# A change to a kernel

A Trainium2 kernel in raw Bass. Each change is traced through the code before it is run; then its result is given, and at the end why.

## The inputs

From the reference program:

~~~python
kernel_name = 'mk_seq_preln_d1_jaxref_r4_b1bb38'
~~~

The reference program's inputs, by name, type and shape:

~~~text
L0_attn_q_x: float32 [4, 2048, 256]
L0_attn_ln1_w: float32 [256]
L0_attn_ln1_b: float32 [256]
L0_attn_wq: float32 [256, 256]
L0_attn_bq: float32 [256]
L0_attn_wk: float32 [256, 256]
L0_attn_bk: float32 [256]
L0_attn_wv: float32 [256, 256]
L0_attn_bv: float32 [256]
L0_attn_wo: float32 [256, 256]
L0_attn_bo: float32 [256]
L0_attn_ln2_w: float32 [256]
L0_attn_ln2_b: float32 [256]
L0_attn_fc_w: float32 [256, 1024]
L0_attn_fc_b: float32 [1024]
L0_attn_proj_w: float32 [1024, 256]
L0_attn_proj_b: float32 [256]
L0_ffn_gate_w: float32 [8, 256]
L0_ffn_gate_b: float32 [8]
L0_ffn_expert_w: float32 [8, 256, 256]
L0_ffn_expert_b: float32 [8, 256]
~~~

## The kernel

This version passes the check below. Parts that the changes do not touch are left out, as marked.

~~~python
import numpy as np
from contextlib import ExitStack
import concourse.bass as bass
from concourse import mybir
BATCH, SEQ, D = 4, 2048, 256
H, HD = 16, 16
MLP = 4 * D
E = 8
TOP = 2
P = 128
NC = D // P
NM = MLP // P
T = 512
SUB = T // P
TILES = BATCH * SEQ // T
PER_BATCH = SEQ // T
RING = 4
XRING = 4
X2RING = 2
SLOTS = 4
NQ = 4
QT = T // NQ
TB = 4
TA = 2 * TB
GG = QT // TA
RG = 4
ROUNDS = GG // RG
K_PARTS, Q_PARTS = (0, 1, 0), (0, 0, 1)
KP = HD * len(K_PARTS)
TERMS = tuple(zip(K_PARTS, Q_PARTS))
EPS = 1e-5
DEN_EPS = 1e-6
LAG = {"L": 0, "DS": 0, "D1": 0, "X": 0, "D2": 0, "QK": 1, "VL": 1, "VT": 1, "B0": 1, "B9": 1, "Y": 2, "N": 2, "A2": 2, "R": 2,
       "H": 2, "J7": 3, "JA": 3, "XS": 4, "J2": 4, "Z": 4, "E": 4, "F1": 7, "F3": 7, "FX": 7, "XL": 7, "F2": 7}
FULL = ["L", "XS", "M1", "J2", "Y", "M2", "DS", "M3", "Z", "D1", "M4", "VL", "XL", "QK", "X", "E", "J7", "F1", "N", "D2", "A2", "F3",
        "FX", "R", "VT", "F2", "B0", "H", "B9", "JA"]
HEAD = ["L", "XS", "M1", "J2", "Y", "M2", "DS", "M3", "Z", "D1", "M4", "VL", "XL", "QK", "E", "X", "J7", "G", "N", "D2", "F1", "A2",
        "F3", "FX", "R", "VT", "F2", "B0", "H", "B9", "JA"]
def of_round(r):
    return "BC" if r[0] == "M" else r[0], int(r[1]) - 1
def rounds(name):
    out = {}
    for r in range(ROUNDS):
        c, b = {
            "pq_full0": (1, 0), "pq_free0": (1, 0), "pq_full1": (1, 0), "pq_free1": (1, 0), "rest_ready": (2, 0),
            "pt_free0": (0, r % 2 == 0), "pt_free1": (0, r % 2 == 1), "am_used": (0, 1),
            "ps_full0": (0, 2 * (r < ROUNDS - 1)), "ps_free0": (0, 2 * (r < ROUNDS - 1)),
            "ps_full1": (0, 2 * (r < ROUNDS - 1)), "ps_free1": (0, 2 * (r < ROUNDS - 1)),
            "nd_out": (0, 16 * (r == ROUNDS - 1)), "num_in": (0, 48 * (r == ROUNDS - 1)),
        }[name]
        out.update({f"B{r + 1}": int(b), f"C{r + 1}": c, f"M{r + 1}": int(b) + c})
    return out
INC = {
    "pt_full0": {"P": 1, "X": 1, "D2": 1, "VT": 1, "H": 1, "F2": 1, "G": 1},
    "pt_free0": {"P": 1, "X": 1, "D2": 1, "VT": 1, "H": 1, "F2": 1, "G": 1, **rounds("pt_free0")},
    "pt_full1": {"X": 1, "D2": 1, "VT": 1, "H": 1, "F2": 1},
    "pt_free1": {"X": 1, "D2": 1, "VT": 1, "H": 1, "F2": 1, **rounds("pt_free1")},
    "pq_full0": {"D2": 1, "F1": 1, "F3": 1, **rounds("pq_full0")},
    "pq_free0": {"D2": 1, "F1": 1, "F3": 1, **rounds("pq_free0")},
    "pq_full1": {"D2": 1, "F1": 1, "F3": 1, **rounds("pq_full1")},
    "pq_free1": {"D2": 1, "F1": 1, "F3": 1, **rounds("pq_free1")},
    "am_used": rounds("am_used"),
    "ps_full0": {"B0": 1, "B9": 1, "D2": 1, "A2": 1, "E": 1, "VT": 1, **rounds("ps_full0")},
    "ps_free0": {"B0": 1, "B9": 1, "D2": 1, "A2": 1, "E": 1, "VT": 1, **rounds("ps_free0")},
    "ps_full1": {"B0": 1, "B9": 1, "D2": 1, "A2": 1, "E": 1, "VT": 1, **rounds("ps_full1")},
    "ps_free1": {"B0": 1, "B9": 1, "D2": 1, "A2": 1, "E": 1, "VT": 1, **rounds("ps_free1")},
    "pj_full0": {"J7": 1}, "pj_free0": {"JA": 1}, "pj_full1": {"J7": 1}, "pj_free1": {"JA": 1},
    "x_in": {"L": 16},
    "x2_out": {"XS": 16}, "x2_in": {"XL": 16},
    "var_ready": {"DS": 1, "A2": 1}, "rstd_ready": {"DS": 1, "A2": 1},
    "varz_ready": {"J2": 1}, "rstdz_ready": {"J2": 1},
    "xhat_ready": {"D1": 1},
    "f_ready": {"D2": 2 * NC}, "hi_ready": {"D2": 2 * NC}, "lo_ready": {"D2": 2 * NC},
    "q_out": {"D2": 32}, "k_out": {"D2": 32}, "v_out": {"D2": 16},
    "q_in": {"QK": 96}, "k_in": {"QK": 96}, "v_in": {"VL": 16 * NQ},
    "nd_out": rounds("nd_out"), "num_in": rounds("num_in"),
    "attnT_ready": {"N": 1},
# ... lines 78 to 89 left out
class Place:
    def __init__(self, stage, i, base, rates):
        self.stage, self.i, self.base, self.rates = stage, i, base, rates
        self.t = i - LAG[stage] if stage in LAG else None
    def at(self, name, more=0):
        value = self.base.get(name, 0) + more
        for index, rate in self.rates:
            if rate.get(name, 0):
                value = index * rate[name] + value
        return value
def total(stages):
    out = {}
    for name, by in INC.items():
        out[name] = sum(by.get(s, 0) for s in stages)
    return out
def plus(a, b, times=1):
    return {k: a.get(k, 0) + times * b.get(k, 0) for k in INC}
def walk(eng, run):
    base = total(["P"])
    def stages(names, i, rates):
        nonlocal base
        for s in names:
            run(Place(s, i, base, rates))
            base = plus(base, total([s]))
    def loop(lo, hi, names):
        nonlocal base
        rate = total(names)
        at = base
        with eng.Fori(0, hi - lo) as k:
            stages(names, k + lo, [(k, rate)])
        base = plus(at, rate, hi - lo)
    first = ["L", "DS", "D1", "X", "D2"]
    second = ["QK", "VL", "VT", "B0", "B9"]
    late = ["XS", "J2", "Z", "E"]
    last = ["XL", "F1", "F3", "FX", "F2"]
    def without(names, *out):
        return [s for s in names if s not in out]
    stages(["L", "DS", "D1", "X", "D2"], 0, [])
    stages(["L", "DS", "D1", "VL", "QK", "X", "D2", "WS", "VT", "B0", "B9"], 1, [])
    stages([s.replace("M", "B") for s in without(FULL, "J7", "JA", *late, *last)], 2, [])
    stages(without(FULL, *late, *last), 3, [])
    loop(4, 7, without(FULL, *last))
    at, rate, head = base, total(FULL), total(HEAD)
    epoch = plus(head, rate, PER_BATCH - 1)
    with eng.Fori(0, 2) as e:
        stages(HEAD, e * PER_BATCH + 7, [(e, epoch)])
        with eng.Fori(0, PER_BATCH - 1) as k:
            stages(FULL, e * PER_BATCH + k + 8, [(e, epoch), (k, rate)])
# ... lines 138 to 144 left out
def build(nc, x, wqkv, wo, fcw, pjw, gw, ew, eb, cols, rows, ident_d, mask_d, out):
    f32 = mybir.dt.float32
    f32r = mybir.dt.float32r
    ALU = mybir.AluOpType
    ACT = mybir.ActivationFunctionType
    AX = mybir.AxisListType.X
    ctx = ExitStack()
    with ctx:
        def sb(name, shape, dt=f32):
            return ctx.enter_context(nc.sbuf_tensor(name, shape, dt))
        def sem(name):
            return ctx.enter_context(nc.semaphore(name))
        w_qkv = sb("w_qkv", [P, 3, NC, D])
# ... lines 158 to 163 left out
        NCOL = 4 * NC + 3 * NC + NM
        col = sb("col", [P, NCOL])
        ln1w, ln1b, ln2w, ln2b = (col[:, NC * n:NC * (n + 1)] for n in range(4))
        b_qkv = col[:, 8:8 + 3 * NC]
        b_fc = col[:, 8 + 3 * NC:8 + 3 * NC + NM]
        row = sb("row", [P, 2 * D + 2 * E])
        ident = sb("ident", [P, P])
        mask = sb("mask", [P, P])
        mhalf = sb("mhalf", [P, 2 * SUB])
        x_sb = sb("x_sb", [P, XRING, SUB, D])
# ... lines 174 to 176 left out
        w_fc32 = zT[:, 2:4].rearrange("p r c t -> p (r c t)").rearrange("p (c m) -> p c m", c=NC)
# ... lines 178 to 204 left out
        vb = sb("vb", [P, NQ * GG, 2 * HD])
# ... lines 206 to 209 left out
        vd = ot
# ... lines 211 to 223 left out
        choice_i = ctx.enter_context(nc.sbuf_tensor("choice_i", [P, 4], mybir.dt.int32))
        pt = [ctx.enter_context(nc.psum_tensor(f"pt{n}", [P, 512], f32)) for n in range(2)]
        pq = [ctx.enter_context(nc.psum_tensor(f"pq{n}", [P, 512], f32)) for n in range(2)]
        ps = [ctx.enter_context(nc.psum_tensor(f"ps{n}", [P, 512], f32)) for n in range(2)]
        pj = [ctx.enter_context(nc.psum_tensor(f"pj{n}", [P, 512], f32)) for n in range(2)]
        qk_dram = [nc.dram_tensor(f"scratch_{n}", (2, 2, 2, D, QT), f32, kind="Internal").ap() for n in "qk"]
        x2_dram = nc.dram_tensor("scratch_x2", (TILES, P, SUB, D), f32, kind="Internal").ap()
        v_dram = nc.dram_tensor("scratch_v", (D, T), f32, kind="Internal").ap()
        nd_dram = nc.dram_tensor("scratch_nd", (NQ, 2 * HD, H, QT), f32, kind="Internal").ap()
        S = {name: sem(name) for name in INC}
        w_in = [sem(f"w_in{n}") for n in range(9)]
        fold_done = sem("fold_done")
        const_done = sem("const_done")
        split_done = sem("split_done")
        x_t = x.rearrange("(n s p) d -> n p s d", s=SUB, p=P)
        out_t = out.rearrange("(n s p) d -> n p s d", s=SUB, p=P)
        block = ctx.enter_context(nc.Block())
        held = sem("held")
        def waiter(eng, own=False):
            def wait(name, value):
                if not isinstance(value, int) or value > 0:
                    eng.wait_ge(S[name], value)
                    if own and not isinstance(value, int):
                        eng.sem_inc(held, 1)
            return wait
        def qk_bank(j):
            return (ps[j], f"ps_full{j}") if j < NC else (pt[j - NC], f"pt_full{j - NC}")
        def vt_bank(u):
            return (pt[u], f"pt_full{u}") if u < 2 else (ps[u - 2], f"ps_full{u - 2}")
        def more_chosen(eng):
            return eng.value_load(choice_i[0:1, TOP:TOP + 1], min_val=0, max_val=1)
        @block.sync
        def _(sp):
            wait = waiter(sp, own=True)
            for n, (dst, src) in enumerate([
                (ident[:, :], ident_d), (col[:, :], cols), (w_qkv[:, :, :, :], wqkv), (row[:, :], rows),
                (mask[:, :], mask_d), (w_fc32, fcw), (w_o32, wo), (w_pj32, pjw),
                (w_g[:, :, :], gw),
            ]):
                sp.dma_start(dst, src).then_inc(w_in[n], 16)
            def run(p):
                at = p.at
                if p.stage == "L":
                    for u in range(2):
                        wait(f"pj_free{u}", at(f"pj_free{u}"))
                    sp.dma_start(x_sb[:, p.t % XRING], x_t[p.t]).then_inc(S["x_in"], 16)
                if p.stage == "XS":
                    for u in range(2):
                        wait(f"pj_free{u}", at(f"pj_free{u}"))
                    sp.dma_start(x2_dram[p.t], x2_sb[:, p.t % X2RING]).then_inc(S["x2_out"], 16)
                if p.stage == "XL":
                    wait("x2_out", at("x2_out"))
                    wait("out_stored", at("out_stored"))
                    sp.dma_start(out_sb[:, :, :], x2_dram[p.t]).then_inc(S["x2_in"], 16)
                if p.stage == "D2":
                    for n, c in enumerate("qk"):
# ... lines 280 to 283 left out
                                         hidden[:, NC * n + m].bitcast(f32).rearrange("p w (f t) -> p (w f) t", f=NQ)
                                         ).then_inc(S[f"{c}_out"], 16)
                if p.stage == "VL":
                    wait("v_out", at("v_out"))
                    wait("nd_out", at("nd_out"))
                    if isinstance(p.t, int) and p.t == 0:
                        sp.wait_ge(const_done, 4)
                    for j in range(NQ):
                        src = v_dram.rearrange("(h d) (j t) -> j d h t", d=HD, j=NQ)
                        sp.dma_start(vd[32 * j:32 * j + HD], src[j]).then_inc(S["v_in"], 16)
                if p.stage == "QK":
                    for b in range(2):
                        wait(f"ps_full{b}", at(f"ps_full{b}"))
                    for n, c, dst, parts in ((0, "q", qd, Q_PARTS), (1, "k", kd, K_PARTS)):
                        wait(f"{c}_out", at(f"{c}_out"))
                        for hf in range(2):
                            for r, w in enumerate(parts):
                                lo = 64 * hf + HD * r
                                sp.dma_start(dst[lo:lo + HD].bitcast(f32),
                                             qk_dram[n][w, hf].rearrange("q (d h) t -> d q (h t)", h=H)
                                             ).then_inc(S[f"{c}_in"], 16)
                if p.stage in ("B4", "M4"):
                    wait("pt_free0", at("pt_free0"))
                    wait("pt_free1", at("pt_free1", 1))
                    sp.dma_start(nd_dram.rearrange("j e h t -> (j e) (h t)"), ot[:, :, :].rearrange("p h t -> p (h t)")
                                 ).then_inc(S["nd_out"], 16)
                    wait("attnT_ready", at("attnT_ready"))
                    wait("nd_out", at("nd_out", 16))
                    for c, dst in ((0, num[:, 0]), (1, num[:, 1]), (2, den)):
                        src = nd_dram[:, P // H * c:P // H * (c + 1)].rearrange("j e h t -> (e h) j t")
                        sp.dma_start(dst.rearrange("p (j t) -> p j t", j=NQ), src).then_inc(S["num_in"], 16)
                if p.stage == "FX":
                    wait("choice_ready", at("choice_ready"))
                    more = more_chosen(sp)
                    with sp.If(more > 0):
                        with sp.Fori(0, E) as e:
                            sp.wait_ge(S["x_sum"], at("x_sum", 2 * e))
                            sp.sem_inc(held, 1)
                            sp.dma_start(w_x, ew[:, e]).then_inc(S["xw_in"], 16)
                            sp.dma_start(b_e[:, TOP], eb[:, e]).then_inc(S["xw_in"], 16)
                    with sp.Else():
                        sp.sem_inc(S["xw_in"], 32 * E)
                if p.stage == "F2":
                    for u in range(2):
                        wait(f"pt_free{u}", at(f"pt_free{u}", 1))
                    sp.dma_start(out_t[p.t], out_sb[:, :, :]).then_inc(S["out_stored"], 16)
            walk(sp, run)
            sp.wait_ge(S["out_stored"], 16 * (TILES + 1))
        @block.gpsimd
        def _(pool):
            wait = waiter(pool)
            nc.gpsimd.memset(mhalf[:, :], -0.5).then_inc(const_done, 1)
            nc.gpsimd.memset(vd[:, :, :], 0.0).then_inc(const_done, 1)
            nc.gpsimd.memset(vb[:, :, :], 1.0).then_inc(const_done, 1)
            nc.gpsimd.memset(held_act[:, :], 0.0).then_inc(const_done, 1)
            nc.gpsimd.memset(zero[:, :], 0.0).then_inc(const_done, 1)
            for j in range(NQ):
                nc.gpsimd.memset(den_eps[32 * j:32 * (j + 1)], DEN_EPS).then_inc(const_done, 1)
                pool.wait_ge(const_done, 6 + 2 * j)
                nc.gpsimd.memset(den_eps[32 * j:32 * j + HD], 0.0).then_inc(const_done, 1)
            pool.wait_ge(const_done, 5 + 2 * NQ)
            pool.wait_ge(w_in[3], 16)
            pool.sem_inc(S["s_ready"], 1)
            pool.sem_inc(S["acc_ready"], 1)
            pool.sem_inc(S["out_stored"], 16)
            for name in ("x_mm", "x_ge", "x_sum"):
                pool.sem_inc(S[name], 1)
            pool.sem_inc(S["xw_in"], 16)
            pool.sem_inc(S["chosen_in"], 16)
            def rows_of(lo):
                return row[:, lo:lo + D].unsqueeze(1).broadcast_to([P, SUB, D])
            def run(p):
                at = p.at
                if p.stage == "DS":
                    wait("var_ready", at("var_ready", 1))
                    nc.gpsimd.tensor_tensor(rs1[:, p.t % RING], var2[:, :, :],
                                            mhalf[:, :].rearrange("p (a s) -> p a s", a=2), ALU.pow).then_inc(S["rstd_ready"], 1)
                if p.stage == "Y":
                    wait("y_ready", at("y_ready", 1))
                    nc.gpsimd.tensor_tensor(x1[:, :, :], x1[:, :, :], rows_of(0), ALU.add).then_inc(S["yb_ready"], 1)
                    slot = x_sb[:, p.t % XRING]
                    nc.gpsimd.tensor_tensor(slot, slot, rows_of(D), ALU.add).then_inc(S["pool_chain"], 1)
                if p.stage == "A2":
                    slot = x_sb[:, p.t % XRING]
                    wait("var_ready", at("var_ready", 1))
                    nc.gpsimd.tensor_tensor(rs[:, :], var2[:, 0], mhalf[:, 0:SUB], ALU.pow).then_inc(S["rstd_ready"], 1)
                    for b in range(2):
                        wait(f"ps_free{b}", at(f"ps_free{b}", 1))
                    wait("pool_chain", at("pool_chain"))
                    pool.sem_inc(held, 1)
                    nc.gpsimd.tensor_tensor(slot, slot, x1[:, :, :], ALU.add).then_inc(S["s_ready"], 1)
                if p.stage == "J2":
                    wait("varz_ready", at("varz_ready", 1))
                    nc.gpsimd.tensor_tensor(rsz[:, :], varz[:, :], mhalf[:, 0:SUB], ALU.pow).then_inc(S["rstdz_ready"], 1)
            walk(pool, run)
        @block.scalar
        def _(act):
            wait = waiter(act)
            act.wait_ge(fold_done, 1)
            act.wait_ge(const_done, 5 + 2 * NQ)
            def run(p):
                at = p.at
                if p.stage == "X":
                    wait("rest_ready", at("rest_ready"))
                    wait("acc_ready", at("acc_ready"))
                    for c in range(NC):
                        wait(f"pt_full{c}", at(f"pt_full{c}", 1))
                        nc.scalar.activation(xhT[:, c], pt[c][:, :], ACT.Identity).then_inc(S[f"pt_free{c}"], 1)
                if p.stage == "D2":
                    nc.scalar.activation(held_act[:, 1:2], held_act[:, 0:1], ACT.Exp)
                    wait("acc_ready", at("acc_ready"))
                    wait("v_out", at("v_out"))
                    for m in range(NC):
                        wait(f"pq_full{m}", at(f"pq_full{m}", 1))
                        nc.scalar.activation(feat_v[:, m], pq[m][:, :], ACT.Identity,
                                             bias=b_qkv[:, 2 * NC + m:2 * NC + m + 1]).then_inc(S[f"pq_free{m}"], 1)
                    wait("v_in", at("v_in"))
                    for m in range(NC):
                        wait(f"pq_free{m}", at(f"pq_free{m}", 1))
                    act.dma_start(v_dram.rearrange("(c p) t -> p c t", p=P), feat_v[:, :, :]).then_inc(S["v_out"], 16)
                    wait("am_used", at("am_used"))
                    def rounded(j):
                        wait("f_ready", at("f_ready", j + 1))
                        src = (fq, fk)[j // NC][:, j % NC]
                        nc.scalar.activation(hidden[:, j, 0], src, ACT.Identity).then_inc(S["hi_ready"], 1)
                    for j in range(2 * NC):
                        bank, full = qk_bank(j)
                        wait(full, at(full, 1))
                        wait("f_ready", at("f_ready", max(j - 1, 0)))
                        nc.scalar.activation(expb[:, j % 2], bank[:, :], ACT.Exp, bias=b_qkv[:, j:j + 1])
                        nc.scalar.activation(relub[:, j % 2], bank[:, :], ACT.Relu,
                                             bias=b_qkv[:, j:j + 1]).then_inc(S[full.replace("full", "free")], 1)
                        if j:
                            rounded(j - 1)
                    rounded(2 * NC - 1)
                if p.stage == "VT":
                    for u in range(4):
                        bank, full = vt_bank(u)
                        wait(full, at(full, 1))
                        src = bank[:, :].rearrange("p (g j e) -> p j g e", g=4, j=NQ)[:, :, :, 0:HD]
                        dst = vb[:, :, :].rearrange("p (j g) e -> p j g e", j=NQ)[:, :, 4 * u:4 * u + 4, 0:HD]
                        nc.scalar.activation(dst, src, ACT.Identity).then_inc(S[full.replace("full", "free")], 1)
                if p.stage == "H":
                    for c in range(NC):
                        wait(f"pt_full{c}", at(f"pt_full{c}", 1))
                        nc.scalar.activation(hT[:, 0, c], pt[c][:, :], ACT.Identity).then_inc(S["h_round"], 1)
                if p.stage[0] in "BCM" and p.stage not in ("B0", "B9"):
                    parts, r = of_round(p.stage)
                    for u in range(2):
                        if "C" in parts:
                            m = 2 * r + u
                            wait(f"pq_full{u}", at(f"pq_full{u}", 1))
                            if m == 0:
                                wait("acc_ready", at("acc_ready"))
                                wait("q_out", at("q_out"))
                                wait("k_out", at("k_out"))
                            wait("rest_ready", at("rest_ready", u - 1 if r else 0))
                            nc.scalar.activation(gelub[:, u], pq[u][:, :], ACT.Gelu, bias=b_fc[:, m:m + 1])
                            nc.scalar.activation(hidden[:, m % SLOTS, 0], pq[u][:, :], ACT.Gelu,
                                                 bias=b_fc[:, m:m + 1]).then_inc(S[f"pq_free{u}"], 1)
                        if "B" in parts and u == 0:
                            wait("am_used", at("am_used", 1))
                            dst = ot[:, :, :].rearrange("p h (a g) -> p g (h a)", g=GG)
                            src = pt[r % 2][:, :].rearrange("p (g a) -> p g a", g=RG)
                            nc.scalar.activation(dst[:, RG * r:RG * (r + 1)], src, ACT.Identity,
                                                 bias=den_eps[:, :]).then_inc(S[f"pt_free{r % 2}"], 1)
                if p.stage == "E":
                    for c in range(NC):
                        wait(f"ps_full{c}", at(f"ps_full{c}", 1))
                        nc.scalar.activation(zT[:, p.t % RING, c], ps[c][:, :], ACT.Identity,
                                             accum_out=pooled[:, c, bass.ds(p.t % RING, 1)]).then_inc(S[f"ps_free{c}"], 1)
# ... lines 455 to 484 left out
                                act.wait_ge(S["x_mm"], at("x_mm", 2 * e + m + 1))
                                nc.scalar.activation(ge[:, m], pq[m][:, :], ACT.Gelu,
                                                     bias=b_e[:, TOP, m:m + 1]).then_inc(S["x_ge"], 1)
                    with act.Else():
                        act.sem_inc(S["x_ge"], 2 * E)
            walk(act, run)
        @block.vector
        def _(dve):
            wait = waiter(dve)
            dve.wait_ge(w_in[1], 16)
            dve.wait_ge(S["pt_full0"], 1)
            nc.vector.tensor_tensor(col[:, 8:8 + 3 * NC + NM], col[:, 8:8 + 3 * NC + NM],
                                    pt[0][:, 0:3 * NC + NM], ALU.add).then_inc(S["pt_free0"], 1)
            for n in range(3):
                for c in range(NC):
                    nc.vector.tensor_scalar(w_qkv[:, n, c], w_qkv[:, n, c], ln1w[:, c:c + 1], None, ALU.mult)
            for c in range(NC):
                last = nc.vector.tensor_scalar(w_fc32[:, c], w_fc32[:, c], ln2w[:, c:c + 1], None, ALU.mult)
            last.then_inc(fold_done, 1)
            dve.wait_ge(w_in[3], 16)
            dve.wait_ge(w_in[4], 16)
            dve.wait_ge(const_done, 4)
            def run(p):
                at = p.at
                links = [0]
                def link(ins):
                    links[0] += 1
                    ins.then_inc(S["dve_chain"], 1)
                    wait("dve_chain", at("dve_chain", links[0]))
                def transposed():
                    wait("pt_full0", at("pt_full0"))
                    wait("pt_full1", at("pt_full1"))
                def hold():
                    nc.vector.memset(held_at[:, :], 0.0)
                def stats(src, into):
                    hold()
                    for s in range(SUB):
                        last = nc.vector.bn_stats(stat[:, s], src[:, s])
                    link(last)
                    hold()
                    for s in range(SUB):
                        last = nc.vector.bn_aggr(into[:, s], stat[:, s])
                    link(last)
                def normed(dst, src, mean, rstd):
                    for s in range(SUB):
                        last = nc.vector.tensor_scalar(dst[:, s], src[:, s], mean(s), rstd(s), ALU.subtract, ALU.mult)
                    return last
                if p.stage in ("DS", "D1", "Y"):
                    slot = p.t % XRING
                    m1 = mv1[:, p.t % RING]
                    r1 = rs1[:, p.t % RING]
                if p.stage == "DS":
                    wait("x_in", at("x_in"))
                    stats(x_sb[:, slot], mv)
                    nc.vector.tensor_copy(m1, mv[:, :, :])
                    nc.vector.tensor_scalar(var2[:, 0], mv[:, :, 1], 1.0 + EPS, EPS * EPS, ALU.mult, ALU.add)
                    nc.vector.tensor_scalar(var2[:, 1], mv[:, :, 1], EPS, None, ALU.add).then_inc(S["var_ready"], 1)
                if p.stage == "D1":
                    wait("rstd_ready", at("rstd_ready"))
                    transposed()
                    wait("lo_ready", at("lo_ready"))
                    normed(xhat, x_sb[:, slot], lambda s: m1[:, s, 0:1], lambda s: r1[:, 0, s:s + 1]).then_inc(S["xhat_ready"], 1)
                if p.stage == "WS":
                    dve.wait_ge(fold_done, 1)
                    dve.wait_ge(w_in[6], 16)
                    dve.wait_ge(w_in[7], 16)
                    for n, (w, w32) in enumerate(((w_o, w_o32), (w_fc, w_fc32), (w_pj, w_pj32))):
                        nc.vector.tensor_copy(w[:, 0], w32).then_inc(split_done, 1)
                        dve.wait_ge(split_done, 2 * n + 1)
                        nc.vector.tensor_tensor(w[:, 1], w32, w[:, 0].bitcast(f32), ALU.subtract).then_inc(split_done, 1)
                if p.stage == "D2":
                    def rest(j):
                        wait("hi_ready", at("hi_ready", j + 1))
                        src = (fq, fk)[j // NC][:, j % NC]
                        nc.vector.tensor_tensor(hidden[:, j, 1], src, hidden[:, j, 0].bitcast(f32),
                                                ALU.subtract).then_inc(S["lo_ready"], 1)
                    for j in range(2 * NC):
                        _, full = qk_bank(j)
                        free = full.replace("full", "free")
                        wait(free, at(free, 1))
                        nc.vector.scalar_tensor_tensor((fq, fk)[j // NC][:, j % NC], expb[:, j % 2], 1.0, relub[:, j % 2],
                                                       ALU.min, ALU.add).then_inc(S["f_ready"], 1)
                        if j:
                            rest(j - 1)
                    rest(2 * NC - 1)
                def masked(h, k):
                    for b in range(2):
                        wait(f"ps_full{b}", at(f"ps_full{b}", k))
                        nc.vector.tensor_tensor(am[:, 2 * b + h].rearrange("p (g n) -> p g n", n=P),
                                                ps[b][:, :].rearrange("p (g n) -> p g n", n=P),
                                                mask[:, :].unsqueeze(1).broadcast_to([P, RG, P]),
                                                ALU.mult).then_inc(S[f"ps_free{b}"], 1)
                if p.stage == "B0":
                    wait("f_ready", at("f_ready"))
# ... lines 579 to 591 left out
                if p.stage == "H":
                    for c in range(NC):
                        wait("h_round", at("h_round", c + 1))
                        nc.vector.tensor_tensor(hT[:, 1, c], pt[c][:, :], hT[:, 0, c].bitcast(f32),
                                                ALU.subtract).then_inc(S[f"pt_free{c}"], 1)
                if p.stage == "N":
                    wait("num_in", at("num_in"))
# ... lines 599 to 602 left out
                if p.stage == "Y":
                    wait("s_ready", at("s_ready"))
                    wait("h_ready", at("h_ready"))
                    normed(x1, x_sb[:, slot], lambda s: m1[:, s, 0:1], lambda s: r1[:, 1, s:s + 1]).then_inc(S["y_ready"], 1)
                if p.stage == "A2":
                    wait("yb_ready", at("yb_ready"))
# ... lines 609 to 676 left out
                if p.stage == "F1":
                    wait("gate_ready", at("gate_ready"))
                    for m in range(NC):
                        wait(f"pq_free{m}", at(f"pq_free{m}", 1))
                        nc.vector.tensor_scalar(acc[:, m], ge[:, m], gtop[:, 0:1], None, ALU.mult).then_inc(S["acc_ready"], 1)
                if p.stage == "F3":
                    for m in range(NC):
                        wait(f"pq_free{m}", at(f"pq_free{m}", 1))
                        wait("acc_ready", at("acc_ready", m))
                        nc.vector.scalar_tensor_tensor(acc[:, m], ge3[:, m], gtop[:, 1:2], acc[:, m],
                                                       ALU.mult, ALU.add).then_inc(S["acc_ready"], 1)
                if p.stage == "FX":
                    more = more_chosen(dve)
                    with dve.If(more > 0):
                        with dve.Fori(0, E) as e:
                            for m in range(NC):
                                dve.wait_ge(S["x_ge"], at("x_ge", 2 * e + m + 1))
                                nc.vector.scalar_tensor_tensor(acc[:, m], ge[:, m], g8[:, REST, bass.ds(e, 1)], acc[:, m],
                                                               ALU.mult, ALU.add).then_inc(S["x_sum"], 1)
                    with dve.Else():
                        dve.sem_inc(S["x_sum"], 2 * E)
                if p.stage == "F2":
                    wait("x2_in", at("x2_in"))
                    for u in range(2):
                        wait(f"pt_full{u}", at(f"pt_full{u}", 1))
                        o = out_sb[:, 2 * u:2 * u + 2]
                        nc.vector.tensor_tensor(o, pt[u][:, :].rearrange("p (s d) -> p s d", d=D), o,
                                                ALU.add).then_inc(S[f"pt_free{u}"], 1)
            walk(dve, run)
        @block.tensor
        def _(pe):
            wait = waiter(pe)
            for n in (0, 1, 2, 5):
                pe.wait_ge(w_in[n], 16)
            for n in range(3 * NC + NM):
                for c in range(NC):
                    if n < 3 * NC:
                        w, b = w_qkv[:, n // NC, c, P * (n % NC):P * (n % NC + 1)], ln1b[:, c:c + 1]
                    else:
                        w, b = w_fc32[:, c, P * (n - 3 * NC):P * (n - 3 * NC + 1)], ln2b[:, c:c + 1]
                    last = nc.tensor.matmul(pt[0][:, n:n + 1], w, b, start=(c == 0), stop=(c == NC - 1))
            last.then_inc(S["pt_full0"], 1)
            pe.wait_ge(fold_done, 1)
            for n in range(6, 9):
                pe.wait_ge(w_in[n], 16)
            def run(p):
                at = p.at
                def bank_q(n, k):
                    wait(f"pq_free{n}", at(f"pq_free{n}", k))
                def transposed(bank, src, c):
                    for s in range(SUB):
                        last = nc.tensor.transpose(bank[:, P * s:P * (s + 1)], src[:, s, P * c:P * (c + 1)], ident[:, :])
                    return last
                def transposes(src):
                    for c in range(NC):
                        wait(f"pt_free{c}", at(f"pt_free{c}"))
                        transposed(pt[c], src, c).then_inc(S[f"pt_full{c}"], 1)
                def expert(w, m):
                    for c in range(NC):
                        last = nc.tensor.matmul(pq[m][:, :], w[:, c, P * m:P * (m + 1)], zT[:, p.t % RING, c],
                                                start=(c == 0), stop=(c == NC - 1))
                    return last
                def copied(k):
                    for c in range(2):
                        wait(f"pt_free{c}", at(f"pt_free{c}", k))
                if p.stage == "X":
                    wait("xhat_ready", at("xhat_ready"))
                    transposes(xhat)
                if p.stage == "D2":
                    copied(0)
                    for j in (4, 5, 0, 1, 2, 3):
                        bank, full = (pq[j % 2], f"pq_full{j % 2}") if j >= 2 * NC else qk_bank(j)
                        free = full.replace("full", "free")
                        wait(free, at(free))
                        for c in range(NC):
                            last = nc.tensor.matmul(bank[:, :], w_qkv[:, j // NC, c, P * (j % NC):P * (j % NC + 1)],
                                                    xhT[:, c], start=(c == 0), stop=(c == NC - 1))
                        last.then_inc(S[full], 1)
                if p.stage == "VT":
                    wait("v_in", at("v_in"))
                    for u in range(4):
                        bank, full = vt_bank(u)
                        free = full.replace("full", "free")
                        wait(free, at(free))
                        for g in range(4):
                            last = nc.tensor.transpose(bank[:, P * g:P * (g + 1)],
                                                       vd[:, :, :].rearrange("p h t -> p (h t)")[:, 4 * u + g::GG], ident[:, :])
                        last.then_inc(S[full], 1)
                def scores(r, h):
                    def group(src, j, g):
                        return src[64 * (j // 2):64 * (j // 2) + KP, j % 2, RG * r + g::GG]
                    for g in range(RG):
                        for j in (h, h + 2):
                            last = nc.tensor.matmul(ps[j // 2][:, P * g:P * (g + 1)], group(kd, j, g), group(qd, j, g),
                                                    start=True, stop=True)
                            if g == RG - 1:
                                last.then_inc(S[f"ps_full{j // 2}"], 1)
                def weighted(r):
                    for g in range(RG):
                        for j in range(NQ):
                            last = nc.tensor.matmul(pt[r % 2][32 * j:32 * j + 32, P * g:P * (g + 1)], vb[:, GG * j + RG * r + g],
                                                    am[:, j, P * g:P * (g + 1)], start=True, stop=True)
                    last.then_inc(S["am_used"], 1)
# ... lines 780 to 793 left out
                def up(m):
                    bank_q(m % 2, 0)
                    if m == 0:
                        wait("h_round", at("h_round"))
                        copied(0)
                    order = [(a, b, c) for a, cb in ((0, (0, 1)), (1, (0,))) for c in range(NC) for b in cb]
                    for n, (a, b, c) in enumerate(order):
                        last = nc.tensor.matmul(pq[m % 2][:, :], w_fc[:, b, c, P * m:P * (m + 1)], hT[:, a, c],
                                                start=(n == 0), stop=(n == len(order) - 1))
                    last.then_inc(S[f"pq_full{m % 2}"], 1)
# ... lines 804 to 810 left out
                elif p.stage[0] in "BCM":
                    parts, r = of_round(p.stage)
                    for u in range(2):
                        if "C" in parts:
                            up(2 * r + u)
                        if "B" in parts and u == 0:
                            for c in (0, 1) if r == 0 else (r % 2,):
                                wait(f"pt_free{c}", at(f"pt_free{c}"))
                            for b in range(2):
                                wait(f"ps_free{b}", at(f"ps_free{b}"))
# ... lines 821 to 889 left out
def kernel(**inputs):
# ... lines 891 to 893 left out
    def chunks(w):
        return np.moveaxis(w.reshape(-1, P, *w.shape[1:]), 1, 0)
    def heads_inner(w):
        return np.swapaxes(w.reshape(*w.shape[:-1], H, HD), -1, -2).reshape(w.shape)
    arrays = {
# ... lines 899 to 908 left out
        "rows": np.tile(np.concatenate([get["attn_bo"], get["attn_proj_b"], get["ffn_gate_b"],
# ... lines 910 to 915 left out
    for name, a in arrays.items():
        a = np.ascontiguousarray(a)
        maps[f"in_{name}"] = a
        args.append(nc.dram_tensor(f"in_{name}", a.shape, mybir.dt.from_np(a.dtype), kind="ExternalInput").ap())
    out = nc.dram_tensor("out", (BATCH * SEQ, D), mybir.dt.float32, kind="ExternalOutput").ap()
# ... lines 921 to 924 left out
~~~

## The check

Each version is built for the chip and then run in the instruction-level simulator with its race detector on. The run must end, and the outputs must be finite and agree with the reference within bounds. A version can fail by a data race, a semaphore race, a deadlock, NaN or inf, wrong values, a read of memory that it has not written, or a refusal by the build. The simulator fills memory that was never written with NaN and refuses most reads of bytes that still belong to an earlier tile. The race detector takes semaphore waits and drains, with what follows from them, as order. Queue order serves between TensorE's matmuls and transposes, except in the row-tile case below; on another engine it does not order a compute instruction's write after an earlier compute instruction's read, whatever the distance. It also counts as data races, when nothing orders them, two engines on one PSUM bank and 32-partition quadrant, reads included; two matmuls from different row tiles of one tiling mode into one bank and quadrant; and two Pool instructions in which different Q7 cores both read or both write the same 16 partitions, the cores being counted from each operand's start partition. A wait on an engine's compute instruction covers its earlier compute instructions. Most reads of SBUF or PSUM bytes last written under another tensor's name are refused, padding included.

## Change 1, to the kernel above

~~~diff
--- before.py
+++ after.py
@@ -51,8 +51,8 @@
         out.update({f"B{r + 1}": int(b), f"C{r + 1}": c, f"M{r + 1}": int(b) + c})
     return out
 INC = {
-    "pt_full0": {"P": 1, "X": 1, "D2": 1, "VT": 1, "H": 1, "F2": 1, "G": 1},
-    "pt_free0": {"P": 1, "X": 1, "D2": 1, "VT": 1, "H": 1, "F2": 1, "G": 1, **rounds("pt_free0")},
+    "pt_full0": {"W1": 1, "WS": 1, "X": 1, "D2": 1, "VT": 1, "H": 1, "F2": 1, "G": 1},
+    "pt_free0": {"W1": 1, "WS": 1, "X": 1, "D2": 1, "VT": 1, "H": 1, "F2": 1, "G": 1, **rounds("pt_free0")},
     "pt_full1": {"X": 1, "D2": 1, "VT": 1, "H": 1, "F2": 1},
     "pt_free1": {"X": 1, "D2": 1, "VT": 1, "H": 1, "F2": 1, **rounds("pt_free1")},
     "pq_full0": {"D2": 1, "F1": 1, "F3": 1, **rounds("pq_full0")},
@@ -60,10 +60,10 @@
     "pq_full1": {"D2": 1, "F1": 1, "F3": 1, **rounds("pq_full1")},
     "pq_free1": {"D2": 1, "F1": 1, "F3": 1, **rounds("pq_free1")},
     "am_used": rounds("am_used"),
-    "ps_full0": {"B0": 1, "B9": 1, "D2": 1, "A2": 1, "E": 1, "VT": 1, **rounds("ps_full0")},
-    "ps_free0": {"B0": 1, "B9": 1, "D2": 1, "A2": 1, "E": 1, "VT": 1, **rounds("ps_free0")},
-    "ps_full1": {"B0": 1, "B9": 1, "D2": 1, "A2": 1, "E": 1, "VT": 1, **rounds("ps_full1")},
-    "ps_free1": {"B0": 1, "B9": 1, "D2": 1, "A2": 1, "E": 1, "VT": 1, **rounds("ps_free1")},
+    "ps_full0": {"B0": 1, "B9": 1, "D2": 1, "A2": 1, "E": 1, **rounds("ps_full0")},
+    "ps_free0": {"B0": 1, "B9": 1, "D2": 1, "A2": 1, "E": 1, **rounds("ps_free0")},
+    "ps_full1": {"B0": 1, "B9": 1, "D2": 1, "A2": 1, "E": 1, **rounds("ps_full1")},
+    "ps_free1": {"B0": 1, "B9": 1, "D2": 1, "A2": 1, "E": 1, **rounds("ps_free1")},
     "pj_full0": {"J7": 1}, "pj_free0": {"JA": 1}, "pj_full1": {"J7": 1}, "pj_free1": {"JA": 1},
     "x_in": {"L": 16},
     "x2_out": {"XS": 16}, "x2_in": {"XL": 16},
@@ -124,8 +124,10 @@
     last = ["XL", "F1", "F3", "FX", "F2"]
     def without(names, *out):
         return [s for s in names if s not in out]
-    stages(["L", "DS", "D1", "X", "D2"], 0, [])
-    stages(["L", "DS", "D1", "VL", "QK", "X", "D2", "WS", "VT", "B0", "B9"], 1, [])
+    stages(["DS"], 0, [])
+    stages(["L"], 1, [])
+    stages(["D1", "W1", "X", "D2"], 0, [])
+    stages(["DS", "D1", "VL", "QK", "X", "D2", "WS", "VT", "B0", "B9"], 1, [])
     stages([s.replace("M", "B") for s in without(FULL, "J7", "JA", *late, *last)], 2, [])
     stages(without(FULL, *late, *last), 3, [])
     loop(4, 7, without(FULL, *last))
@@ -234,6 +236,7 @@
         w_in = [sem(f"w_in{n}") for n in range(9)]
         fold_done = sem("fold_done")
         const_done = sem("const_done")
+        x0_in = sem("x0_in")
         split_done = sem("split_done")
         x_t = x.rearrange("(n s p) d -> n p s d", s=SUB, p=P)
         out_t = out.rearrange("(n s p) d -> n p s d", s=SUB, p=P)
@@ -248,13 +251,12 @@
             return wait
         def qk_bank(j):
             return (ps[j], f"ps_full{j}") if j < NC else (pt[j - NC], f"pt_full{j - NC}")
-        def vt_bank(u):
-            return (pt[u], f"pt_full{u}") if u < 2 else (ps[u - 2], f"ps_full{u - 2}")
         def more_chosen(eng):
             return eng.value_load(choice_i[0:1, TOP:TOP + 1], min_val=0, max_val=1)
         @block.sync
         def _(sp):
             wait = waiter(sp, own=True)
+            sp.dma_start(x_sb[:, 0], x_t[0]).then_inc(x0_in, 16)
             for n, (dst, src) in enumerate([
                 (ident[:, :], ident_d), (col[:, :], cols), (w_qkv[:, :, :, :], wqkv), (row[:, :], rows),
                 (mask[:, :], mask_d), (w_fc32, fcw), (w_o32, wo), (w_pj32, pjw),
@@ -290,7 +292,7 @@
                         sp.wait_ge(const_done, 4)
                     for j in range(NQ):
                         src = v_dram.rearrange("(h d) (j t) -> j d h t", d=HD, j=NQ)
-                        sp.dma_start(vd[32 * j:32 * j + HD], src[j]).then_inc(S["v_in"], 16)
+                        sp.dma_start(vd[j:NQ * HD:NQ], src[j]).then_inc(S["v_in"], 16)
                 if p.stage == "QK":
                     for b in range(2):
                         wait(f"ps_full{b}", at(f"ps_full{b}"))
@@ -298,8 +300,8 @@
                         wait(f"{c}_out", at(f"{c}_out"))
                         for hf in range(2):
                             for r, w in enumerate(parts):
-                                lo = 64 * hf + HD * r
-                                sp.dma_start(dst[lo:lo + HD].bitcast(f32),
+                                lo = 64 * hf + r
+                                sp.dma_start(dst[lo:lo + KP:len(parts)].bitcast(f32),
                                              qk_dram[n][w, hf].rearrange("q (d h) t -> d q (h t)", h=H)
                                              ).then_inc(S[f"{c}_in"], 16)
                 if p.stage in ("B4", "M4"):
@@ -417,12 +419,11 @@
                             rounded(j - 1)
                     rounded(2 * NC - 1)
                 if p.stage == "VT":
-                    for u in range(4):
-                        bank, full = vt_bank(u)
-                        wait(full, at(full, 1))
-                        src = bank[:, :].rearrange("p (g j e) -> p j g e", g=4, j=NQ)[:, :, :, 0:HD]
-                        dst = vb[:, :, :].rearrange("p (j g) e -> p j g e", j=NQ)[:, :, 4 * u:4 * u + 4, 0:HD]
-                        nc.scalar.activation(dst, src, ACT.Identity).then_inc(S[full.replace("full", "free")], 1)
+                    for u in range(2):
+                        wait(f"pt_full{u}", at(f"pt_full{u}", 1))
+                        src = pt[u][:, :].rearrange("p (g d j) -> p j g d", d=HD, j=NQ)
+                        dst = vb[:, :, :].rearrange("p (j g) e -> p j g e", j=NQ)[:, :, GG // 2 * u:GG // 2 * (u + 1), 0:HD]
+                        nc.scalar.activation(dst, src, ACT.Identity).then_inc(S[f"pt_free{u}"], 1)
                 if p.stage == "H":
                     for c in range(NC):
                         wait(f"pt_full{c}", at(f"pt_full{c}", 1))
@@ -491,19 +492,6 @@
         @block.vector
         def _(dve):
             wait = waiter(dve)
-            dve.wait_ge(w_in[1], 16)
-            dve.wait_ge(S["pt_full0"], 1)
-            nc.vector.tensor_tensor(col[:, 8:8 + 3 * NC + NM], col[:, 8:8 + 3 * NC + NM],
-                                    pt[0][:, 0:3 * NC + NM], ALU.add).then_inc(S["pt_free0"], 1)
-            for n in range(3):
-                for c in range(NC):
-                    nc.vector.tensor_scalar(w_qkv[:, n, c], w_qkv[:, n, c], ln1w[:, c:c + 1], None, ALU.mult)
-            for c in range(NC):
-                last = nc.vector.tensor_scalar(w_fc32[:, c], w_fc32[:, c], ln2w[:, c:c + 1], None, ALU.mult)
-            last.then_inc(fold_done, 1)
-            dve.wait_ge(w_in[3], 16)
-            dve.wait_ge(w_in[4], 16)
-            dve.wait_ge(const_done, 4)
             def run(p):
                 at = p.at
                 links = [0]
@@ -534,6 +522,8 @@
                     m1 = mv1[:, p.t % RING]
                     r1 = rs1[:, p.t % RING]
                 if p.stage == "DS":
+                    if isinstance(p.t, int) and p.t == 0:
+                        dve.wait_ge(x0_in, 16)
                     wait("x_in", at("x_in"))
                     stats(x_sb[:, slot], mv)
                     nc.vector.tensor_copy(m1, mv[:, :, :])
@@ -544,8 +534,24 @@
                     transposed()
                     wait("lo_ready", at("lo_ready"))
                     normed(xhat, x_sb[:, slot], lambda s: m1[:, s, 0:1], lambda s: r1[:, 0, s:s + 1]).then_inc(S["xhat_ready"], 1)
+                if p.stage == "W1":
+                    dve.wait_ge(w_in[1], 16)
+                    dve.wait_ge(const_done, 4)
+                    wait("pt_full0", at("pt_full0", 1))
+                    nc.vector.tensor_tensor(b_qkv, b_qkv, pt[0][:, 0:3 * NC], ALU.add).then_inc(S["pt_free0"], 1)
+                    for n in range(3):
+                        for c in range(NC):
+                            last = nc.vector.tensor_scalar(w_qkv[:, n, c], w_qkv[:, n, c], ln1w[:, c:c + 1], None, ALU.mult)
+                    last.then_inc(fold_done, 1)
                 if p.stage == "WS":
-                    dve.wait_ge(fold_done, 1)
+                    wait("pt_full0", at("pt_full0", 1))
+                    nc.vector.tensor_tensor(b_fc, b_fc, pt[0][:, 0:NM], ALU.add).then_inc(S["pt_free0"], 1)
+                    for c in range(NC):
+                        last = nc.vector.tensor_scalar(w_fc32[:, c], w_fc32[:, c], ln2w[:, c:c + 1], None, ALU.mult)
+                    last.then_inc(fold_done, 1)
+                    dve.wait_ge(fold_done, 2)
+                    dve.wait_ge(w_in[3], 16)
+                    dve.wait_ge(w_in[4], 16)
                     dve.wait_ge(w_in[6], 16)
                     dve.wait_ge(w_in[7], 16)
                     for n, (w, w32) in enumerate(((w_o, w_o32), (w_fc, w_fc32), (w_pj, w_pj32))):
@@ -706,18 +712,7 @@
         @block.tensor
         def _(pe):
             wait = waiter(pe)
-            for n in (0, 1, 2, 5):
-                pe.wait_ge(w_in[n], 16)
-            for n in range(3 * NC + NM):
-                for c in range(NC):
-                    if n < 3 * NC:
-                        w, b = w_qkv[:, n // NC, c, P * (n % NC):P * (n % NC + 1)], ln1b[:, c:c + 1]
-                    else:
-                        w, b = w_fc32[:, c, P * (n - 3 * NC):P * (n - 3 * NC + 1)], ln2b[:, c:c + 1]
-                    last = nc.tensor.matmul(pt[0][:, n:n + 1], w, b, start=(c == 0), stop=(c == NC - 1))
-            last.then_inc(S["pt_full0"], 1)
-            pe.wait_ge(fold_done, 1)
-            for n in range(6, 9):
+            for n in range(3):
                 pe.wait_ge(w_in[n], 16)
             def run(p):
                 at = p.at
@@ -739,6 +734,22 @@
                 def copied(k):
                     for c in range(2):
                         wait(f"pt_free{c}", at(f"pt_free{c}", k))
+                if p.stage == "W1":
+                    for n in range(3 * NC):
+                        for c in range(NC):
+                            last = nc.tensor.matmul(pt[0][:, n:n + 1], w_qkv[:, n // NC, c, P * (n % NC):P * (n % NC + 1)],
+                                                    ln1b[:, c:c + 1], start=(c == 0), stop=(c == NC - 1))
+                    last.then_inc(S["pt_full0"], 1)
+                    pe.wait_ge(fold_done, 1)
+                if p.stage == "WS":
+                    for n in range(5, 9):
+                        pe.wait_ge(w_in[n], 16)
+                    wait("pt_free0", at("pt_free0"))
+                    for n in range(NM):
+                        for c in range(NC):
+                            last = nc.tensor.matmul(pt[0][:, n:n + 1], w_fc32[:, c, P * n:P * (n + 1)], ln2b[:, c:c + 1],
+                                                    start=(c == 0), stop=(c == NC - 1))
+                    last.then_inc(S["pt_full0"], 1)
                 if p.stage == "X":
                     wait("xhat_ready", at("xhat_ready"))
                     transposes(xhat)
@@ -754,14 +765,13 @@
                         last.then_inc(S[full], 1)
                 if p.stage == "VT":
                     wait("v_in", at("v_in"))
-                    for u in range(4):
-                        bank, full = vt_bank(u)
-                        free = full.replace("full", "free")
-                        wait(free, at(free))
-                        for g in range(4):
-                            last = nc.tensor.transpose(bank[:, P * g:P * (g + 1)],
-                                                       vd[:, :, :].rearrange("p h t -> p (h t)")[:, 4 * u + g::GG], ident[:, :])
-                        last.then_inc(S[full], 1)
+                    rows, n = vd[0:NQ * HD].rearrange("p h t -> p (h t)"), NQ * HD
+                    for u in range(2):
+                        wait(f"pt_free{u}", at(f"pt_free{u}"))
+                        pe.sem_inc(held, 1)
+                        for g in range(GG // 2):
+                            last = nc.tensor.transpose(pt[u][:, n * g:n * (g + 1)], rows[:, GG // 2 * u + g::GG], ident[0:n, 0:n])
+                        last.then_inc(S[f"pt_full{u}"], 1)
                 def scores(r, h):
                     def group(src, j, g):
                         return src[64 * (j // 2):64 * (j // 2) + KP, j % 2, RG * r + g::GG]
~~~

### Trace

1. The diff, hunk by hunk.
   - `INC`: `pt_full0`/`pt_free0` swap `P` for `W1` and `WS`. The four `ps_*` tables lose `VT`.
   - `walk`: the prologue becomes DS(0), L(1), D1/W1/X/D2(0), then DS(1) onwards without L.
   - New semaphore `x0_in`. `vt_bank` is removed. Sync first loads `x_sb[:, 0]`.
   - `VL` writes `vd[j:64:4]`. `QK` writes `dst[lo:lo+48:3]`.
   - ACT `VT`: two `pt` banks, new view into `vb`.
   - DVE: the preamble is split into `W1` and `WS`. DS(0) waits on `x0_in`.
   - PE: the preamble is split likewise. `VT` uses 64-row transposes into `pt[0]` and `pt[1]`, plus `sem_inc(held, 1)`.

2. `pt_full0` values. PE increments: W1 gives 1, X(0) 2, D2(0) 3, X(1) 4, D2(1) 5, WS 6, VT 7. The consumers' `at(..., 1)` give DVE W1 1, ACT X(0) 2, ACT D2(0) 3, DVE WS 6 and ACT VT 7. `pt_free0` follows: DVE 1, ACT 2 to 5, DVE 6, ACT 7. PE waits 1 before X(0), 5 before WS and 6 before VT. Each increment needs the previous full, so no foreign increment can meet a wait. A middle trip adds one rate per iteration to both tables, since W1 and WS stay outside loops.

3. Does PE in W1 overrun anything? `pt[0]` is untouched before it. It waits `w_in[0..2]`, which cover `ident`, `col` and `w_qkv`. DVE W1 waits `w_in[1]` and `pt_full0 >= 1`; the latter carries `w_in[2]` and the end of PE's reads of `w_qkv` before the in-place scaling. PE then waits `fold_done >= 1` before D2. X(0) waits `pt_free0 >= 1`, so DVE's read of the bank is over. Closed.

4. ACT starts at `fold_done >= 1`, but `b_fc` is now finished only in WS. Who orders the GELU's read of it? The first C stage is i=3. ACT waits `pq_full`, set by `up`, which at m=0 runs `copied(0)`. That waits `pt_free` increments made by DVE in H, later on DVE than WS. A wait on an engine's compute instruction covers its earlier compute instructions, so the `b_fc` write is ordered. `w_fc` is covered by the same chain.

5. WS. PE waits `w_in[5..8]` and `pt_free0 >= 5`, then writes columns 0 to 7 of `pt[0]`. DVE waits 6, adds 8 columns to `b_fc`, scales `w_fc32`, and waits `fold_done >= 2` before the split copies. The waits for `w_in[6]` and `w_in[7]` remain; `w_in[5]` arrives through PE. The mask and row waits (`w_in[4]`, `w_in[3]`) come before B0, where the mask is first used. `w_fc32` lies in `zT[:, 2:4]`; E first writes slot 2 at i=6, later. A deadlock would need ACT D2(1) to want DVE WS, but its `f_ready` comes from DVE D2(1), before WS. Closed.

6. The two `fold_done` increments come from DVE alone, and the second follows a wait for `pt_full0 >= 6`, far behind the first. PE and ACT had passed their waits for 1 by then, since X and D2 had to run. No ambiguous meeting.

7. The input loads. L(0) is gone; tile 0 uses `x0_in`. DS(1) waits `x_in >= 16`, with L(1) the only load before. Could L(2) add partial increments to that wait? The Trainium skill's DMA page warns that two DMAs in flight on one semaphore can fill each other's counts. L(2) is issued after sync has walked VL and QK of tile 0 and D2(1). D2's waits are partly left out, but its scratch stores read `hidden` for tile 1, which exists only after DS(1) passed its wait. The printed data flow closes this. Afterwards the count at DS(i) is 16·i with L(1..i) issued, consistent in the loops.

8. DS(0) before the constants: it touches `held_at`, `stat`, `mv`, `mv1` and `var2`, none of which the printed Pool memsets write. Pool waits for its own `const_done` 13 before using `mhalf`. D1(0) waits `rstd_ready >= 1`; `transposed()` evaluates to 0, and nothing has read `xhat`. DS(1) overwrites `mv` after D1(0)'s rstd wait, which stands behind `var_ready`. Closed.

9. `QK` with stride. For hf=1, r=2, lo=66 and the slice 66:114:3 names 16 partitions, the last 111. Row 64·hf+3d+r holds part r of d in both `kd` and `qd`, and `group` reads 48 rows from 64·hf. The contraction is permuted identically on both sides, so the sums agree up to rounding. All 48 rows are written. The partition step is in dim 0 of a DMA pattern. The skill's one-row rule is for compute engines; for DMA it objects to steps in later dims only.

10. `VL` puts (d, j) at partition 4d+j, 16 partitions per j, 64 in all, disjoint. The later write into `ot`'s bytes stays behind `nd_out`, and for tile 0 behind `const_done >= 4`, which includes the memset of `vd`.

11. PE `VT`. `rows` is [64, 2048]; `rows[:, 8u+g::16]` is [64, 128]. The identity is [64, 64] and the output [128, 64]. Eight of them fill 512 columns, one 2 KiB bank. For u=1, g=7 the offset is 15, still 128 columns. K=64 is row tile 0. The 48-row scores use both row tiles but write `ps`, and `pt` writers elsewhere are full-height. Different row tiles of one mode therefore do not meet in a bank.

12. ACT `VT` reads column 64g+4d+j as `(g d j)`, shape [128, 4, 8, 16]. The destination has j 4, g 8u to 8u+7, e 16: the same shape, three free dims. `weighted` reads `vb[:, 16j+4r+g]`, matching. The ones in columns 16 to 31 stay. `vb` reuse against older `weighted` reads is covered by `pt_full`, later on PE.

13. Removing `ps` from VT takes away waits for `ps_full`/`ps_free` there. B0's scores still need the bank free; B0's lines are left out. The printed `at("ps_free…")` in later rounds drops the same count on every engine, as do QK's `ps_full` waits. `ot` is rewritten by ACT in B1 after ACT passed both `pt_full` waits, the last covering all transposes. Closed on the printed lines.

14. `pe.sem_inc(held, 1)` joins increments by Sync and Pool; no printed line waits on `held`. Local names `rows` and `n` in PE's `run` shadow nothing that PE's `run` uses on the printed lines.

15. Forecast: no count, shape or layout breaks. The riskiest new access is ACT's read of `b_fc` after a relaxed `fold_done` gate, closed by `copied(0)` in `up(0)` through DVE's H increments. Left-out B0 waits and the partition-strided DMA destinations leave some residual doubt. A pass is expected.

Verdict before the run: it passes the check (chance of passing: 82 in 100).

### Result

The version passed the check. It also gave the right result on a Trainium2 chip.

## Why change 1 passed

A near version failed with a semaphore race:

~~~text
SemaphoreRace: SP (I-62) increments semaphore 117:x_in from 16 to 32 and is not ordered after DVE (I-3127)'s wait for it >= 16, which can be met by SP (I-52) (incremented it to 16) and also by this update: on hardware the wait may pass after either.
~~~

From that version to this one:

~~~diff
--- before.py
+++ after.py
@@ -66,5 +66,5 @@
     "ps_free1": {"B0": 1, "B9": 1, "D2": 1, "A2": 1, "E": 1, **rounds("ps_free1")},
     "pj_full0": {"J7": 1}, "pj_free0": {"JA": 1}, "pj_full1": {"J7": 1}, "pj_free1": {"JA": 1},
-    "x_in": {"P": 16, "L": 16},
+    "x_in": {"L": 16},
     "x2_out": {"XS": 16}, "x2_in": {"XL": 16},
     "var_ready": {"DS": 1, "A2": 1}, "rstd_ready": {"DS": 1, "A2": 1},
@@ -237,4 +237,5 @@
         fold_done = sem("fold_done")
         const_done = sem("const_done")
+        x0_in = sem("x0_in")
         split_done = sem("split_done")
         x_t = x.rearrange("(n s p) d -> n p s d", s=SUB, p=P)
@@ -256,5 +257,5 @@
         def _(sp):
             wait = waiter(sp, own=True)
-            sp.dma_start(x_sb[:, 0], x_t[0]).then_inc(S["x_in"], 16)
+            sp.dma_start(x_sb[:, 0], x_t[0]).then_inc(x0_in, 16)
             for n, (dst, src) in enumerate([
                 (ident[:, :], ident_d), (col[:, :], cols), (w_qkv[:, :, :, :], wqkv), (row[:, :], rows),
@@ -522,4 +523,6 @@
                     r1 = rs1[:, p.t % RING]
                 if p.stage == "DS":
+                    if isinstance(p.t, int) and p.t == 0:
+                        dve.wait_ge(x0_in, 16)
                     wait("x_in", at("x_in"))
                     stats(x_sb[:, slot], mv)
@@ -766,4 +769,5 @@
                     for u in range(2):
                         wait(f"pt_free{u}", at(f"pt_free{u}"))
+                        pe.sem_inc(held, 1)
                         for g in range(GG // 2):
                             last = nc.tensor.transpose(pt[u][:, n * g:n * (g + 1)], rows[:, GG // 2 * u + g::GG], ident[0:n, 0:n])
~~~

The weak place is the early load of tile 0. `walk` now runs `stages(["DS"], 0, [])` and then `stages(["L"], 1, [])`. Sync therefore issues load 0, nine weight loads and load 1 with no positive wait between them, since `pj_free0` and `pj_free1` are still 0.

In the near version loads 0 and 1 both raised `x_in`, with `"P": 16` as the base, and DS(0) waited for 16. The message names SP I-52, which raised it to 16, and SP I-62, which raises it to 32, unordered after DVE's wait. The numbers fit: nine loads lie between the two.

The deciding rule is in the message: a later increment that could meet a wait must be ordered after that wait, or after the increments that the wait counted. The Trainium skill's DMA page gives the hardware reason. A DMA posts its 16 in parts, so two in flight on one semaphore can reach 16 before the first has landed.

Here `.then_inc(x0_in, 16)` is the only increment of `x0_in`, and `dve.wait_ge(x0_in, 16)` needs all of it. With `"x_in": {"L": 16}`, `at("x_in")` is 0 at DS(0), so no wait on `x_in` is emitted. DS(1) waits for 16 from load 1 alone. Load 2 follows Sync's D2(1), whose waits are partly left out. The added `pe.sem_inc(held, 1)` has no part in this message.

The trace in hindsight. The forecast was right. Step 7 came nearest: it saw that "tile 0 uses `x0_in`" and applied the shared-semaphore hazard, but to load 2 against DS(1). It did not say that load 1 against DS(0) is the pair which the separate semaphore protects. Step 15 ranked the read of `b_fc` first instead.

Step 7's order for load 2 rests partly on Sync's left-out D2 lines. Step 13 rests on left-out B0 lines, and step 11's "full-height" claim on `pt` writers not all printed. The pass settles these doubts for the checker, as well as the partition-strided loads. The correct result on the chip agrees.

To carry over. When a prologue is reordered so that a second DMA load is issued before the first is consumed, check whether both raise one semaphore. The first wait, if it asks for less than both loads add, needs its own semaphore, or an order that puts the second increment after that wait or after the first load's increment.
